# A change to a kernel

A Trainium2 kernel in raw Bass. Each change is traced through the code before it is run; then its result is given, and at the end why.

## The inputs

From the reference program:

~~~python
kernel_name = 'mk_gnn_ffn_d2_gnn_r8_6c7230'
~~~

The reference program's inputs, by name, type and shape:

~~~text
x: float32 [3750, 256]
src: int32 [60000]
dst: int32 [60000]
edge_attr_20: float32 [60000, 20]
edge_type_8: int32 [60000]
L0_gnn_conv_weights: float32 [8, 4, 256, 64]
L0_gnn_attn_l: float32 [8, 4, 64]
L0_gnn_attn_r: float32 [8, 4, 64]
L0_gnn_h_bias: float32 [256]
L0_ffn_sW1: float32 [256, 256]
L0_ffn_sb1: float32 [256]
L0_ffn_sW2: float32 [256, 128]
L0_ffn_sb2: float32 [128]
L0_ffn_sW3: float32 [128, 256]
L0_ffn_sb3: float32 [256]
L0_ffn_eW1: float32 [4, 256, 128]
L0_ffn_eb1: float32 [4, 128]
L0_ffn_eW2: float32 [4, 128, 64]
L0_ffn_eb2: float32 [4, 64]
L0_ffn_eW3: float32 [4, 64, 256]
L0_ffn_eb3: float32 [4, 256]
L0_ffn_gW: float32 [256, 4]
L0_ffn_gb: float32 [4]
L1_gnn_Wf1: float32 [20, 256]
L1_gnn_bf1: float32 [256]
L1_gnn_Wf2: float32 [256, 256]
L1_gnn_bf2: float32 [256]
L1_gnn_Wu1: float32 [256, 256]
L1_gnn_bu1: float32 [256]
L1_gnn_Wu2: float32 [256, 256]
L1_gnn_bu2: float32 [256]
L1_gnn_gamma: float32 [256]
L1_gnn_beta: float32 [256]
L1_ffn_gate_w: float32 [256, 16]
L1_ffn_gate_b: float32 [16]
L1_ffn_w1: float32 [16, 256, 512]
L1_ffn_w2: float32 [16, 256, 512]
L1_ffn_w3: float32 [16, 512, 256]
~~~

## The kernel

This version passes the check below. Parts that the changes do not touch are left out, as marked.

~~~python
from contextlib import ExitStack
import concourse.bass as bass
from concourse import mybir
ALU = mybir.AluOpType
ACT = mybir.ActivationFunctionType
AX = mybir.AxisListType
F32 = mybir.dt.float32
BF16 = mybir.dt.bfloat16
U16 = mybir.dt.uint16
I32 = mybir.dt.int32
P = 128
NODES, D = 3750, 256
NT = -(-NODES // P)
TAIL = NODES - (NT - 1) * P
PADN = NT * P
# ... lines 16 to 19 left out
K = 4
ET = 588
TS = ET + -(-EJ // P)
# ... lines 23 to 25 left out
assert 0 < EV <= EJ and (EDGES + NT * (K * P - 1)) // (K * P) <= ET // K and ET % (3 * K) == 0
LATE = 152
COLS0 = 32, 32, 187, EJ - LATE - 251
COLS1 = 71, ET // K - 4, 30, 10, EJ - (ET // K - 4) - 40 - 71 - 59, 59
assert sum(COLS0) + LATE == EJ == sum(COLS1)
RELS, HEADS, HD = 8, 4, 64
FW = D + HEADS
# ... lines 33 to 35 left out
MT = 74
assert (2 * NODES + EX1 * (P - 1)) // P <= MT
RAMP = 640
# ... lines 39 to 44 stand in the diff
    def __enter__(self):
        self.ctx.__enter__()
        return self
# ... lines 48 to 54 left out
    def sb(self, name, shape, dt=F32):
        return self.ctx.enter_context(self.nc.sbuf_tensor(f"{self.name}_{name}", shape, dt))
    def ps(self, name, shape, dt=F32):
        return self.ctx.enter_context(self.nc.psum_tensor(f"{self.name}_{name}", shape, dt))
    def sem(self, name):
        self.sems.append(self.nc.alloc_semaphore(name=f"{self.name}_{name}"))
        return self.sems[-1]
# ... lines 62 to 66 left out
        self.eng, self.sem, self.n = eng, sem, 0
# ... lines 68 to 71 left out
def bcast(ap, dims):
    return bass.AP(ap.tensor, ap.offset, [list(ap.ap[0])] + [list(d) for d in dims])
# ... lines 74 to 77 left out
        self.eng, self.sem, self.start, self.n = eng, sem, start, 0
# ... lines 79 to 84 left out
def wait_positive(eng, sem, n):
    if not isinstance(n, int) or n > 0:
        eng.wait_ge(sem, n)
def keep_apart(eng):
    eng.nop(nofuse=True)
def flat(ap, pattern="p a b -> p (a b)"):
    return ap.rearrange(pattern)
# ... lines 92 to 101 left out
def constants(nc, c, a, x_res, dst, src, typ, dst_loaded, src_loaded):
    with Stage(nc, "const") as s:
        made, dv, edged, placed = s.sem("made"), s.sem("dv"), s.sem("edged"), s.sem("placed")
# ... lines 105 to 113 left out
        def _(pool):
            nc.gpsimd.memset(x_res[:, NT - 1, :], 0.0).then_inc(made, 1)
            nc.gpsimd.iota(ramp_i[:, :], pattern=[[1, RAMP]], base=0, channel_multiplier=0).then_inc(made, 1)
            nc.gpsimd.memset(c["ident"][:, :], 0.0).then_inc(made, 1)
            nc.gpsimd.memset(c["before"][:, :], 1.0).then_inc(made, 1)
            nc.gpsimd.memset(c["upto"][:, :], 1.0).then_inc(made, 1)
            nc.gpsimd.memset(c["beyond"][:, :], 1.0).then_inc(made, 1)
            pool.wait_ge(made, 6)
            nc.gpsimd.affine_select(out=c["ident"][:, :], in_=c["ident"][:, :], compare_op=ALU.not_equal, fill=1.0,
                                    base=0, pattern=[[-1, P]], channel_multiplier=1).then_inc(made, 1)
            nc.gpsimd.affine_select(out=c["before"][:, :], in_=c["before"][:, :], compare_op=ALU.is_gt, fill=0.0,
                                    base=0, pattern=[[1, P]], channel_multiplier=-1).then_inc(made, 1)
            nc.gpsimd.affine_select(out=c["beyond"][:, :], in_=c["beyond"][:, :], compare_op=ALU.is_ge, fill=0.0,
# ... lines 127 to 130 left out
        def _(dve):
            nc.vector.memset(dst[96:P, EV:EJ], PADN).then_inc(edged, 1)
            nc.vector.memset(src[96:P, EV:EJ], PADN).then_inc(edged, 1)
            nc.vector.memset(typ[96:P, EV:EJ], 0).then_inc(edged, 1)
            nc.vector.memset(c["place"][:, :], 0.0).then_inc(placed, 1)
            dve.wait_ge(placed, 1)
            nc.vector.memset(c["place"][:, NT - 1:NT], 1.0).then_inc(dv, 1)
# ... lines 138 to 144 stand in the diff
            nc.vector.tensor_copy(c["beforeb"][:, :], c["before"][:, :]).then_inc(dv, 1)
            for q in range(3):
                nc.vector.tensor_copy(c["thrice"][32 * q:32 * q + 32, :], c["ident"][32 * q:32 * q + 32, 32 * q:32 * q + 32]).then_inc(dv, 1)
def positions(nc, name, c, n_part, n_free, bins, bin_f, pos_f, lane_f, tile_f, tile_bin, group=1, side=None):
# ... lines 149 to 151 left out
    with Stage(nc, name) as s:
# ... lines 153 to 160 left out
        dv, pe_s = s.sem("dv"), s.sem("pe")
# ... lines 162 to 165 left out
        before = c["before"]
# ... lines 167 to 171 left out
        def _(pe):
            pe.wait_ge(counted, 1)
            nc.tensor.matmul(pp[0:bins, 0, 0:1], cnt[q, :], c["ones"][q, 0:1], start=True, stop=True).then_inc(pe_s, 1)
# ... lines 175 to 180 left out
            nc.tensor.matmul(pp[0:1, 3, :], c["ones"][0:bins, 0:1], reached[:, :], start=True, stop=True).then_inc(pe_s, 1)
# ... lines 182 to 243 left out
def layer_norm(nc, name, c, x_res, xnT, table=None, add=False, side=None, fill=None, gate=None, stats=None, between=None, ahead=None):
    SL, BEHIND = 5, 2
    assert NT % SL == 0
    with Stage(nc, name) as s:
# ... lines 248 to 251 left out
        dv, seen, var_ready, std_ready = s.sem("dv"), s.sem("seen"), s.sem("var_ready"), s.sem("std_ready")
        row_ready, turned, copied, added = s.sem("row_ready"), s.sem("turned_done"), s.sem("copied"), s.sem("added")
# ... lines 254 to 264 left out
        def _(dve):
            v = nc.vector
            if stats is None:
                with dve.Fori(0, NT) as t:
                    v.bn_stats(flat(st[:, bass.ds(t, 1), :]), flat(x_res[:, bass.ds(t, 1), :])).then_inc(seen, 1)
# ... lines 270 to 281 left out
            def normalise(t, i, u):
                wait_positive(dve, turned, t - SL + 1)
# ... lines 284 to 288 left out
                v.tensor_scalar(row[u][:, :], x, rstd[:, bass.ds(t, 1)], shift[:, bass.ds(t, 1)], ALU.mult, ALU.add).then_inc(row_ready, 1)
# ... lines 290 to 299 left out
        def _(act):
            act.wait_ge(var_ready, 1)
            nc.scalar.activation(t0[:, :], var[:, :], ACT.Sqrt, bias=c["ln_eps"][:, 0:1]).then_inc(std_ready, 1)
            def keep(t, i, u):
                act.wait_ge(turned, t + 1)
                nc.scalar.activation(xnT[:, :, bass.ds(t * P, P)], pst[u][:, :, :], ACT.Copy).then_inc(copied, 1)
            tiles(act, keep)
        @block.tensor
        def _(pe):
            def turn(t, i, u):
# ... lines 310 to 312 left out
                    ins = nc.tensor.transpose(pst[u][:, h, :], row[u][:, h * P:(h + 1) * P], c["ident"][:, :])
                ins.then_inc(turned, 1)
# ... lines 315 to 359 left out
def rank(nc, name, c, binb, bins, tiles, stride, addr_i, tile_bin, group, busy=None, side=None, keep=None):
    SIZE = group * P
    shift = SIZE.bit_length() - 1
    SLOTS = 4
    with Stage(nc, name) as s:
        mask = s.sb("mask", [P, bins, EJ], BF16)
        total, incl, base, rest = (s.sb(n, [bins, EJ]) for n in ("total", "incl", "base", "rest"))
        middle, parts = s.sb("middle", [bins, EJ], BF16), s.sb("parts", [96, EJ], BF16)
# ... lines 368 to 374 left out
        dv, masked, totalled, rounded, ended = (s.sem(n) for n in ("dv", "masked", "totalled", "rounded", "ended"))
# ... lines 376 to 381 left out
        def _(pe):
# ... lines 383 to 404 left out
            nc.tensor.matmul(ptiles[0:1, :], c["ones"][0:bins, 0:1], reached[:, :], start=True, stop=True).then_inc(counted, 1)
        @block.vector
        def _(dve):
# ... lines 408 to 410 left out
            for b in range(bins):
                v.tensor_scalar(mask[:, b, :], binb.out[:, :], float(b), None, ALU.is_equal).then_inc(masked, 1)
# ... lines 413 to 460 left out
def edge_records(nc, c, a, x_res, dst, src, typ, dst_loaded, src_loaded, rec0, rec1, empty1, addr0, addr1, bins0, bins1, table0, late):
    with Stage(nc, "keys") as k:
        empty0 = k.sb("empty0", [P, ET // TABLE0_PARTS, W0])
# ... lines 464 to 466 left out
        def fill(s):
            cleared, filled, zeroed = s.sem("cleared"), s.sem("filled"), s.sem("zeroed")
            def programs(block):
                @block.gpsimd
                def _(pool):
                    nc.gpsimd.memset(attr[96:P, EV:EJ, :], 0.0).then_inc(zeroed, 1)
                    pool.wait_ge(zeroed, 1)
                    nc.gpsimd.memset(empty0[:, :, :], 0.0).then_inc(cleared, 1)
# ... lines 475 to 481 stand in the diff
                @block.sync
                def _(sp):
                    sp.wait_ge(cleared, 3)
                    rows0 = table0.rearrange("(p t) w -> p t w", p=P)[:, 0:ET, :].rearrange("p (i t) w -> p i t w", i=TABLE0_PARTS)
                    for i in range(TABLE0_PARTS):
                        sp.dma_start(rows0[:, i], empty0[:, :, :]).then_inc(filled, 16)
                    sp.dma_start(x_res[:, 0:NT - 1, :], a["x"][0:(NT - 1) * P, :].rearrange("(t p) d -> p t d", p=P)).then_inc(x_loaded, 16)
                    sp.dma_start(x_res[0:TAIL, NT - 1, :], a["x"][(NT - 1) * P:NODES, :]).then_inc(x_loaded, 16)
# ... lines 490 to 493 left out
        def send(s):
            sender = Sender(nc, s, table0, rec0, addr0, 0, COLS0[0])
            kept = s.sem("attr_kept")
            def programs(block):
# ... lines 498 to 501 left out
                def _(act):
                    act.wait_ge(attr_loaded, 48)
                    nc.scalar.activation(rec1[:, :, 0:NG], attr[:, :, :], ACT.Copy).then_inc(kept, 1)
# ... lines 505 to 534 left out
def place_edges(nc, c, late, placed, stored, side, more):
# ... lines 536 to 538 left out
    with Stage(nc, "place0") as s:
        lane_is = [s.sb(f"lane_is{u}", [P, C, P]) for u in range(2)]
        tile_is = [s.sb(f"tile_is{u}", [P, C, ET]) for u in range(2)]
        whole, part, source, none = s.sb("whole", [P, ET], I32), s.sb("part", [P, ET], I32), s.sb("source", [P, ET]), s.sb("none", [P, ET])
        found = s.ps("found", [P, 1024])
        dv, marked, summed = (s.sem(n) for n in ("dv", "marked", "summed"))
# ... lines 545 to 556 left out
        def _(pe):
            for j in chunks:
                for i in range(C):
                    first, last = j + i == 0, j * C + i == LATE - 1
                    pe.wait_ge(marked, j * (C + 1) + i + 2)
                    for lo, hi in ((0, 512), (512, ET)):
                        ins = nc.tensor.matmul(found[:, lo:hi], lane_is[j % 2][:, i, :], tile_is[j % 2][:, i, lo:hi], start=first, stop=last)
                ins.then_inc(summed, 1)
        @block.vector
        def _(dve):
            v, do = nc.vector, Chain(dve, dv)
            for j in chunks:
                u, cols = j % 2, slice(j * C, (j + 1) * C)
                wait_positive(dve, summed, j - 1)
                v.tensor_tensor(lane_is[u][:, :, :], bcast(c["ramp"][:, 0:P], [[0, C], [1, P]]),
                                late.lane[:, cols].unsqueeze(2).broadcast_to([P, C, P]), ALU.is_equal).then_inc(marked, 1)
                for i in range(C):
                    e = j * C + i
                    v.tensor_scalar(tile_is[u][:, i, :], c["ramp"][:, 0:ET], late.tile[:, e:e + 1], late.value[:, e:e + 1],
# ... lines 576 to 582 stand in the diff
            do(v.tensor_scalar(part[:, :], whole[:, :], 7, None, ALU.bitwise_and))
            do(v.tensor_copy(placed[:, :, 2], part[:, :]))
            do(v.tensor_scalar(whole[:, :], whole[:, :], 3, None, ALU.logical_shift_right))
            do(v.tensor_copy(source[:, :], whole[:, :]))
            do(v.scalar_tensor_tensor(out=source[:, :], in0=placed[:, :, 2], scalar=float(PADN), in1=source[:, :], op0=ALU.mult, op1=ALU.add))
            do(v.tensor_tensor(placed[:, :, 0], source[:, :], none[:, :], ALU.add))
class ProjectionWeights:
    def __init__(self, nc, s, a):
        self.nc, self.a = nc, a
        self.w, self.wr = s.sb("w", [P, 2, RELS, FW]), s.sb("wr", [P, 2, RELS * HEADS])
        self.al, self.ar = s.sb("al", [P, RELS, D]), s.sb("ar", [P, RELS, D])
        self.prod = s.sb("prod", [P, RELS * D])
        self.w_loaded, self.a_loaded, self.made = s.sem("w_loaded"), s.sem("a_loaded"), s.sem("w_made")
    def load(self, sp):
        cw = self.a["L0_gnn_conv_weights"].rearrange("r h (c p) d -> c p r h d", p=P)
        for k in range(2):
            for r in range(RELS):
                sp.dma_start(self.w[:, k, r, 0:D].rearrange("p (h d) -> p h d", h=HEADS), cw[k, :, r]).then_inc(self.w_loaded, 16)
        for t, name in ((self.al, "L0_gnn_attn_l"), (self.ar, "L0_gnn_attn_r")):
            sp.dma_start(flat(t[:, :, :]), rows(self.a[name].rearrange("r h d -> (r h d)"))).then_inc(self.a_loaded, 16)
    STEPS = 8
    def make(self, dve, n):
        v = self.nc.vector
        k, vec, dest = [(0, self.al, self.w[:, 0, :, D:FW]), (0, self.ar, self.wr[:, 0, :].rearrange("p (r h) -> p r h", r=RELS)),
                        (1, self.al, self.w[:, 1, :, D:FW]), (1, self.ar, self.wr[:, 1, :].rearrange("p (r h) -> p r h", r=RELS))][n // 2]
        if n == 0:
            dve.wait_ge(self.w_loaded, 16 * 2 * RELS)
            dve.wait_ge(self.a_loaded, 32)
        wait_positive(dve, self.made, n)
        if n % 2 == 0:
            v.tensor_tensor(self.prod[:, :].rearrange("p (r f) -> p r f", r=RELS), self.w[:, k, :, 0:D], vec[:, :, :], ALU.mult).then_inc(self.made, 1)
        else:
            v.tensor_reduce(dest, self.prod[:, :].rearrange("p (r h d) -> p r h d", r=RELS, h=HEADS), AX.X, ALU.add).then_inc(self.made, 1)
def project(nc, m, xnT, er, feat, out, stored, send_side):
    w, wr = m.w, m.wr
    with Stage(nc, "proj") as s:
        xs = [s.sb(f"xs{u}", [P, 2, P]) for u in range(2)]
        ps = [s.ps(f"ps{r}", [P, 512]) for r in range(7)]
# ... lines 621 to 633 stand in the diff
                    keep_apart(sp)
# ... lines 635 to 643 stand in the diff
                    wait_positive(dve, stored[u], i * 16)
                    for r in range(ON_ACT, RELS):
                        dve.wait_ge(mm, t * RELS + r + 1)
                        v.tensor_copy(out[u][:, r, :], ps[r % 7][:, 0:FW]).then_inc(ev_v, 1)
                    dve.wait_ge(er_done, t + 1)
                    v.tensor_copy(flat(er[:, bass.ds(t, 1), :]), pe_er[:, 0:RELS * HEADS]).then_inc(ev_v, 1)
# ... lines 650 to 653 left out
        def _(act):
            def take(t, u):
                nc.scalar.activation(xs[u][:, :, :], xnT[:, :, bass.ds(t * P, P)], ACT.Copy).then_inc(xs_ready, 1)
            def tile(t, u, i, last=False):
# ... lines 658 to 661 left out
                for r in range(ON_ACT):
                    act.wait_ge(mm, t * RELS + r + 1)
                    nc.scalar.activation(out[u][:, r, :], ps[r][:, 0:FW], ACT.Copy).then_inc(ev_a, 1)
# ... lines 665 to 673 left out
        def _(pe):
            def tile(t, u, first=False):
                pe.wait_ge(xs_ready, t + 1)
                for r in range(RELS):
                    if r == RELS - 1:
                        pe.wait_ge(ev_a, t * ON_ACT + 1)
                    elif not first and r == 0:
                        pe.wait_ge(ev_v, (t - 1) * MOVES_V + RELS - ON_ACT)
# ... lines 682 to 702 left out
def attend(nc, c, a, er, acc, x_res, rec1, addr1, table0, table1, feat, bins0, placed, more):
    GROUPS, SLOTS, DEPTH = ET // K, 4, 4
# ... lines 705 to 707 left out
    ROWS = 2 * K * HEADS
    four = range(SLOTS)
    with Stage(nc, "att") as s:
        recs = s.sb("recs", [P, ET, W0])
        rowidx = s.sb("rowidx", [P, ET], I32)
        typ = s.sb("typ", [P, ET, RELS], BF16)
# ... lines 714 to 720 stand in the diff
        keep = [s.sb(f"keep{u}", [P, HEADS]) for u in four]
        f = [s.sb(f"f{u}", [P, K, HEADS, H1]) for u in range(2)]
        ert = s.sb("ert", [P, K, HEADS, RELS])
        ers, z = s.sb("ers", [P, K, HEADS]), s.sb("z", [P, K, HEADS])
        tmax, drop = s.sb("tmax", [P, HEADS]), s.sb("drop", [P, HEADS])
        mnew = [s.sb(f"mnew{u}", [P, HEADS]) for u in four]
        binf, fresh, reset = s.sb("binf", [1, GROUPS]), s.sb("fresh", [1, GROUPS]), s.sb("reset", [P, GROUPS])
        mparts = s.sb("mparts", [P, 2, HEADS], BF16)
        erparts = s.sb("erparts", [P, 3, NT, RELS * HEADS], BF16)
        rest = s.sb("rest", [P, NT, RELS * HEADS])
# ... lines 731 to 733 left out
        pmax = s.ps("pmax", [P, K, HEADS, P])
        pT, pE = s.ps("pT", [P, 1024], BF16), s.ps("pE", [ROWS, 1024], BF16)
        terms = s.ps("terms", [P, 2, K, 2 * RELS * HEADS])
        per, pme = terms[:, 0, :, :], terms[:, 1, :, :]
        psum = s.ps("psum", [P, 512])
        bias = s.sb("bias", [P, D])
# ... lines 740 to 746 stand in the diff
        fresh_ready, fresh_spread = s.sem("fresh_ready"), s.sem("fresh_spread")
        me_ready, keep_ready, below_ready, ex_ready = (s.sem(n) for n in ("me_ready", "keep_ready", "below_ready", "ex_ready"))
# ... lines 749 to 751 left out
        def in_steps(eng, step):
# ... lines 753 to 756 left out
            with eng.Fori(2, GROUPS // SLOTS) as i:
                for u in four:
# ... lines 759 to 766 left out
        def _(sp):
            sp.dma_start(recs[:, :, :], table0.rearrange("(p t) w -> p t w", p=P)[:, 0:ET, :]).then_inc(loaded, 16)
            sp.dma_start(bias[:, :], rows(a["L0_gnn_h_bias"])).then_inc(bias_loaded, 16)
            sp.wait_ge(loaded, 16)
        @block.gpsimd
        def _(pool):
# ... lines 773 to 775 left out
            for g in range(GROUPS):
# ... lines 777 to 780 left out
                for k in range(K):
                    nc.gpsimd.indirect_dma_start(
                        out=got[u][:, k, :], out_offset=None, in_=feat,
# ... lines 784 to 789 left out
            for u in four:
# ... lines 791 to 793 left out
        def _(dve):
            v, do = nc.vector, Chain(dve, ready)
            do(v.tensor_copy(erparts[:, 0], er[:, :, :]))
            do(v.tensor_tensor(rest[:, :, :], er[:, :, :], erparts[:, 0], ALU.subtract))
# ... lines 798 to 803 stand in the diff
                v.tensor_reduce(select[:, :], c["ident"][0:ROWS, 0:ROWS].rearrange("r (q k h) -> r k q h", q=2, k=K), AX.XY, ALU.add).then_inc(ready, 1)
            with_bins = Chain(dve, fresh_ready)
            v.memset(fresh[:, 0:1], 1.0)
# ... lines 807 to 809 left out
            v.tensor_tensor(x_res[:, :, :], x_res[:, :, :], bcast(bias[:, :], [[0, NT], [1, D]]), ALU.add).then_inc(ready, 1)
# ... lines 811 to 814 left out
            v.tensor_tensor(recs[:, :, 1:3], recs[:, :, 1:3], placed[:, :, 1:3], ALU.add).then_inc(merged, 1)
            dve.wait_ge(merged, 2)
            v.tensor_tensor(typ[:, :, :], bcast(c["ramp"][:, 0:RELS], [[0, ET], [1, RELS]]),
# ... lines 818 to 824 stand in the diff
                def running_maximum(out, done):
                    v.scalar_tensor_tensor(out=out, in0=mnew[s3][:, :], scalar=reset[:, bass.ds(g2, 1)], in1=tmax[:, :],
                                           op0=ALU.add, op1=ALU.max).then_inc(done, 1)
                if 1 in parts:
                    at = [spread_at(s1, q) for q in range(2)]
                    dve.wait_ge(er_ready, g1 + 1)
                    v.tensor_tensor(ert[:, :, :, :], per[:, :, 0:RELS * HEADS].rearrange("p k (r h) -> p k h r", r=RELS),
# ... lines 832 to 838 stand in the diff
                if 4 in parts:
                    bin4 = bin_of(dve, g4)
                if 1 in parts:
                    dve.wait_ge(picked, g1 + 1)
                    v.tensor_reduce(ers[:, :, :], ert[:, :, :, :], AX.X, ALU.add).then_inc(ers_ready, 1)
                if 3 in parts:
# ... lines 845 to 847 left out
                    v.tensor_tensor(f[(u - 3) % 2][:, 0:n, :, 0:HD], got[s3][:, 0:n, 0:D].rearrange("p k (h d) -> p k h d", h=HEADS),
                                    ex[:, 0:n, :].unsqueeze(3).broadcast_to([P, n, HEADS, HD]), ALU.mult).then_inc(f_ready, 1)
                if 1 in parts:
                    dve.wait_ge(got_s[s1], ((i + 1) if u else i) * 16 * K)
                    dve.wait_ge(ers_ready, g1 + 1)
                    v.tensor_tensor(z[:, :, :], ers[:, :, :], got[s1][:, :, D:FW], ALU.add).then_inc(z_ready, 1)
                if 4 in parts:
                    dve.wait_ge(sum_ready, g4 + 1)
                    dve.wait_ge(shrunk_ready, (g4 + 1) * HEADS)
                    v.tensor_tensor(flat(flat(acc[:, bass.ds(bin4, 1), :, :], "p a b c -> p a (b c)")), flat(shrunk[:, :, :]), psum[:, 0:HEADS * H1], ALU.add).then_inc(acc_done, 1)
                if 1 in parts:
                    dve.wait_ge(z_ready, g1 + 1)
                    v.scalar_tensor_tensor(out=e[s1][:, :, :], in0=z[:, :, :], scalar=SLOPE, in1=z[:, :, :], op0=ALU.mult, op1=ALU.max).then_inc(e_done, 1)
                if 2 in parts:
                    dve.wait_ge(max_ready, g2 + 1)
                    v.tensor_reduce(tmax[:, :], pmax[:, :, :, :].rearrange("p k h e -> p h k e"), AX.XY, ALU.max).then_inc(tmax_ready, 1)
                if 1 in parts:
                    dve.wait_ge(high, g1 + 1)
                    v.tensor_tensor(at[1], e[s1][:, :, :], at[0], ALU.subtract).then_inc(e_ready, 1)
# ... lines 867 to 882 left out
        def _(act):
            nc.scalar.activation(acc[:, :, :, :].rearrange("p t h f -> p t (h f)"), bcast(c["ramp"][:, 0:HEADS * H1], [[0, NT], [1, HEADS * H1]]),
                                 ACT.Copy, scale=0.0).then_inc(zeroed, 1)
            act.wait_ge(zeroed, 1)
            def step(t, i, u, parts):
                s1, s2, s3, s4 = ((u - d) % SLOTS for d in (1, 2, 3, 4))
                def products(k):
                    for h in range(HEADS):
                        nc.scalar.activation(f[(u - 3) % 2][:, k, h, 0:HD], got[s3][:, k, h * HD:(h + 1) * HD], ACT.Copy,
                                             scale=ex[:, k, h:h + 1]).then_inc(last_ready, 1)
                if 3 in parts:
# ... lines 894 to 897 left out
                    nc.scalar.activation(ex[:, :, :], below[:, :, :], ACT.Exp).then_inc(ex_ready, 1)
                    wait_positive(act, sum_ready, g - 1)
                    nc.scalar.activation(f[(u - 3) % 2][:, :, :, HD], below[:, :, :], ACT.Exp).then_inc(col_ready, 1)
# ... lines 901 to 911 stand in the diff
                if 1 in parts:
                    g = t - 1
                    act.wait_ge(e_done, g + 1)
                    wait_positive(act, spread_turned, g - 3)
                    nc.scalar.activation(spread_at(s1, 0), e[s1][:, :, :], ACT.Copy).then_inc(high, 1)
# ... lines 917 to 923 stand in the diff
                    wait_positive(act, acc_done, g)
                    act.wait_ge(keep_ready, g + 1)
                    for h in range(HEADS):
                        nc.scalar.activation(shrunk[:, h, :], flat(acc[:, bass.ds(bin3, 1), h, :]), ACT.Copy,
                                             scale=keep[s3][:, h:h + 1]).then_inc(shrunk_ready, 1)
                if 1 in parts:
                    g = t - 1
                    act.wait_ge(spread_turned, g + 1)
                    wait_positive(act, max_ready, g - 1)
                    nc.scalar.activation(flat(eT[(u - 1) % 2][:, :, :]), pE[:, 0:HEADS * P], ACT.Copy).then_inc(eT_ready, 1)
# ... lines 934 to 937 left out
                    nc.scalar.activation(keep[s2][:, :], drop[:, :], ACT.Exp).then_inc(keep_ready, 1)
            in_steps(act, step)
        @block.tensor
# ... lines 941 to 947 stand in the diff
                    for k in ks:
                        if k >= ON_DVE:
                            pe.wait_ge(last_ready, g * LAST + (k - ON_DVE + 1) * HEADS)
                        ins = nc.tensor.matmul(psum[:, 0:HEADS * H1], oh[s3][:, k, :], flat(f[(u - 3) % 2][:, k, :, :]), start=(k == 0), stop=(k == K - 1))
                    return ins
                if 3 in parts:
                    g = t - 3
                    wait_positive(pe, acc_done, g)
                    pe.wait_ge(col_ready, g + 1)
                    pe.wait_ge(f_ready, g + 1)
# ... lines 958 to 967 stand in the diff
                if 0 in parts:
                    pe.wait_ge(ohT_ready, t + 1)
                    wait_positive(pe, picked, t)
                    for k in range(K):
                        for n in range(3):
                            ins = nc.tensor.matmul(per[:, k, 0:RELS * HEADS], ohT[u][:, k, :], flat(erparts[:, n, bass.ds(bin0, 1), :]),
                                                   start=(n == 0), stop=(n == 2))
                    ins.then_inc(er_ready, 1)
                if 1 in parts:
# ... lines 977 to 979 left out
                    for h in range(HEADS):
                        ins = nc.tensor.transpose(pE[:, h * P:(h + 1) * P], spread[s1][:, h, :], c["identb"][:, :])
                    ins.then_inc(spread_turned, 1)
                if 2 in parts:
# ... lines 984 to 986 left out
                    for k in range(K):
                        for n in range(2):
                            ins = nc.tensor.matmul(pme[:, k, 0:HEADS], ohT[s2][:, k, :], mparts[:, n, :], start=(n == 0), stop=(n == 1))
# ... lines 990 to 992 left out
                if 1 in parts:
                    g = t - 1
# ... lines 995 to 1001 stand in the diff
                    ins.then_inc(max_ready, 1)
            in_steps(pe, step)
def make_consts(s):
# ... lines 1005 to 1011 stand in the diff
    with Stage(nc, "join") as s:
        rden = s.sb("rden", [P, NT, HEADS])
        dv = s.sem("dv")
        block = s.block()
        @block.vector
        def _(dve):
            v, do = nc.vector, Chain(dve, dv)
# ... lines 1019 to 1022 left out
            do(v.tensor_tensor(heads, heads, flat(rden[:, :, :]).unsqueeze(2).broadcast_to([P, NT * HEADS, HD]), ALU.mult))
            do(v.tensor_tensor(xh, xh, heads, ALU.add))
def route(nc, name, c, gate, mask, top, side=None):
    E = gate.experts
    with Stage(nc, name) as s:
        pr, score, down = s.sb("pr", [P, NT, E]), s.sb("score", [P, NT, E]), s.sb("down", [P, E])
        red = s.sb("red", [P, NT])
        shifted, powers, dv = (s.sem(k) for k in ("shifted", "powers", "dv"))
# ... lines 1031 to 1089 left out
def mixture(nc, c, m, xnT, x_res, mask, top, st, side):
    G, N = 3, 3 * P
# ... lines 1092 to 1094 left out
    with Stage(nc, "mixf") as s:
        gate = s.sb("gate", [P, NT, EX0])
        s1, s2 = s.sb("s1", [P, 2, N]), s.sb("s2", [P, N])
# ... lines 1098 to 1101 left out
        dv, biased, joined, seen = (s.sem(n) for n in ("dv", "biased", "joined", "seen"))
# ... lines 1103 to 1166 left out
        def _(act):
# ... lines 1168 to 1170 left out
            def group(i, first=False):
                for j in range(6):
# ... lines 1173 to 1175 left out
                    dest, bias = (s1[:, j, :], b1[:, j:j + 1]) if j < 2 else (h1[:, j - 2, :], eb1[:, j - 2:j - 1])
                    nc.scalar.activation(dest, banks[order1[j]][:, 0:N], ACT.Relu, bias=bias).then_inc(r1, 1)
                for j in range(5):
# ... lines 1179 to 1182 left out
                    if j == 0:
                        nc.scalar.activation(s2[:, :], bank[:, 0:N], ACT.Relu, bias=b2[:, 0:1]).then_inc(r2, 1)
                    else:
                        nc.scalar.activation(h2[0:64, j - 1, :], bank[0:64, 0:N], ACT.Relu, bias=eb2[:, j - 1:j]).then_inc(r2, 1)
# ... lines 1187 to 1190 left out
        def _(dve):
# ... lines 1192 to 1201 left out
            v.tensor_tensor(e3w[64:65, :, :], e3w[64:65, :, :], bcast(b3[64:65, :], [[0, EX0], [1, D]]), ALU.add).then_inc(joined, 1)
            def group(i):
                count = Steps(dve, added, i * G * 5)
                for t in range(G):
# ... lines 1206 to 1218 left out
                    v.bn_stats(flat(st[:, bass.ds(i * G + t, 1), :]), x).then_inc(seen, 1)
# ... lines 1220 to 1222 left out
def convolve(nc, c, a, agg, table1, xtab, bins1):
    GROUPS, SLOTS = ET1 // K, 3
    EARLY = 9
    N = K * P
    ROWS = 6 * NG
    with Stage(nc, "conv") as s:
        two, three = range(2), range(SLOTS)
# ... lines 1230 to 1240 left out
        oh = [s.sb(f"onehot{u}", [P, K, P]) for u in three]
        filt = s.sb("filt", [P, K, D])
        msg = [s.sb(f"msg{u}", [P, K, D]) for u in three]
        pT = s.ps("pT", [ROWS, N], BF16)
# ... lines 1245 to 1247 left out
        loaded, prep, w_cut, w_placed, dv = (s.sem(n) for n in ("loaded", "prep", "w_cut", "w_placed", "dv"))
        wf1_loaded, early_loaded, all_loaded = (s.sem(n) for n in ("wf1_loaded", "early_loaded", "all_loaded"))
        h_ready, attr_ready, turned, attrT_ready = (s.sem(n) for n in ("h_ready", "attr_ready", "turned", "attrT_ready"))
        layer1, act_ready, filtered, oh_ready = (s.sem(n) for n in ("layer1", "act_ready", "filtered", "oh_ready"))
# ... lines 1252 to 1292 left out
        def _(act):
            act.wait_ge(loaded, LOADED)
            act.wait_ge(early_loaded, 16)
            def step(t, i, u, parts):
                s1, s2 = (u - 1) % 3, (u - 2) % 3
# ... lines 1298 to 1314 left out
        def _(pe):
            pe.wait_ge(loaded, LOADED)
            pe.wait_ge(w_placed, 16 * 6)
            def step(t, i, u, parts):
                s1, s2, s3, s4 = ((u - d) % 3 for d in range(1, 5))
# ... lines 1320 to 1323 left out
                        ins = nc.tensor.transpose(pT[:, k * P:(k + 1) * P], flat(attr[s1][:, k, :, :, :], "p a b n -> p (a b n)"), c["identb"][:, :])
# ... lines 1325 to 1420 left out
def update(nc, c, a, agg, x_res, sums):
    G, N = NT // 3, 3 * P
    LEFT = NODES - (G - 1) * N
    with Stage(nc, "upd") as s:
        two = range(2)
# ... lines 1426 to 1431 left out
        scale, shift = s.sb("scale", [P, 2]), s.sb("shift", [P, 2])
# ... lines 1433 to 1438 left out
        loaded, dv = s.sem("loaded"), s.sem("dv")
        turned, copied, layer1, act1, layer2, kept = (s.sem(n) for n in ("turned", "copied", "layer1", "act1", "layer2", "kept"))
# ... lines 1441 to 1460 left out
                        ins = nc.tensor.transpose(pa[h][:, j * P:(j + 1) * P], agg[:, i * 3 + j, h * P:(h + 1) * P], c["ident"][:, :])
# ... lines 1462 to 1490 left out
                    ins = nc.tensor.transpose(back[t % 4][:, h * P:(h + 1) * P], col[i % 2][:, h, j * P:(j + 1) * P], c["ident"][:, :])
                ins.then_inc(returned, 1)
        @block.scalar
        def _(act):
# ... lines 1495 to 1499 left out
            def bend(i):
                for h in two:
                    act.wait_ge(layer1, i * 2 + h + 1)
                    wait_positive(act, layer2, (i - 1) * 2)
                    nc.scalar.activation(h1[i % 2][:, h, :], p1[h][:, 0:N], ACT.Silu, bias=b1[:, h:h + 1]).then_inc(act1, 1)
# ... lines 1505 to 1511 left out
            nc.scalar.activation(scale[:, :], mv[:, :, 1], ACT.Sqrt, bias=c["bn_eps"][:, 0:1]).then_inc(std_ready, 1)
            act.wait_ge(scale_ready, 1)
            for i in range(G):
                wait_positive(act, returned, (i - 1) * 3)
                for h in two:
                    nc.scalar.activation(col[i % 2][:, h, :], hT[:, h, i * N:(i + 1) * N], ACT.Identity,
                                         bias=shift[:, h:h + 1], scale=scale[:, h:h + 1]).then_inc(taken, 1)
# ... lines 1519 to 1551 left out
def routed(nc, c, a, mask, top, x_res, xtab, total):
    with Stage(nc, "rt") as S:
# ... lines 1554 to 1560 left out
        two = range(2)
# ... lines 1562 to 1570 left out
        with Stage(nc, "pick") as s:
            tmp, red = s.sb("tmp", [P, NT, EX1]), s.sb("red", [P, NT])
            dv, cleared = s.sem("dv"), s.sem("cleared")
            block = s.block()
            @block.gpsimd
            def _(pool):
                nc.gpsimd.iota(token[:, :], pattern=[[P, NT]], base=1, channel_multiplier=1).then_inc(cleared, 1)
            @block.sync
            def _(sp):
                sp.dma_start(total[0:(NT - 1) * P, :].rearrange("(t p) d -> p t d", p=P), x_res[:, 0:NT - 1, :]).then_inc(based, 16)
                sp.dma_start(total[(NT - 1) * P:NODES, :], x_res[0:TAIL, NT - 1, :]).then_inc(based, 16)
# ... lines 1582 to 1589 left out
                    do(v.scalar_tensor_tensor(out=last, in0=c["beyond"][:, :], scalar=100.0, in1=last, op0=ALU.mult, op1=ALU.add))
# ... lines 1591 to 1595 left out
        with Stage(nc, "place") as s:
# ... lines 1597 to 1602 left out
            id_f, none = s.sb("id_f", [P, MT]), s.sb("none", [P, MT])
            found = s.ps("found", [P, 2, MT])
            dv, numbered, tiled, marked, summed = (s.sem(n) for n in ("dv", "numbered", "tiled", "marked", "summed"))
# ... lines 1606 to 1623 left out
            def _(dve):
# ... lines 1625 to 1627 left out
                v.tensor_scalar(free_row[:, :], number[:, 0:1], float(NODES), None, ALU.add).then_inc(numbered, 1)
                for j in chunks:
# ... lines 1630 to 1634 left out
                    v.tensor_tensor(tile_is[u][:, :, :], bcast(c["ramp"][:, 0:MT], [[0, C], [1, MT]]), wide(tile_f[:, cols], MT), ALU.is_equal).then_inc(tiled, 1)
                    v.tensor_tensor(lane_is[u][:, :, :], bcast(c["ramp"][:, 0:P], [[0, C], [1, P]]), wide(lane_f[:, cols], P), ALU.is_equal).then_inc(marked, 1)
                    dve.wait_ge(tiled, j + 1)
                    v.tensor_tensor(parts[u][:, :, 0, :], tile_is[u][:, :, :], wide(number[:, lo:lo + C], MT), ALU.mult).then_inc(marked, 1)
                    v.tensor_tensor(parts[u][:, :, 1, :], tile_is[u][:, :, :], wide(top[k][:, lo:lo + C], MT), ALU.mult).then_inc(marked, 1)
# ... lines 1640 to 1647 left out
        with Stage(nc, "moe") as s:
# ... lines 1649 to 1652 left out
            pT = s.ps("pT", [P, 2, P])
# ... lines 1654 to 1657 left out
            turned, xT_ready, up, gate_ready, hid_ready, down = (
                s.sem(n) for n in ("turned", "xT_ready", "up", "gate_ready", "hid_ready", "down"))
# ... lines 1660 to 1688 left out
            def _(pool):
                BEHIND = 4
                pool.wait_ge(based, 32)
                for t in range(MT + BEHIND):
                    if t < MT:
                        if t >= 2:
                            pool.wait_ge(turned, t - 1)
# ... lines 1696 to 1717 left out
            def _(pe):
                def step(i, u, parts):
                    t, w = i * 2 + u, 1 - u
                    if 0 in parts:
# ... lines 1722 to 1725 left out
                            ins = nc.tensor.transpose(pT[:, h, :], got[u][:, h * P:(h + 1) * P], c["ident"][:, :])
                        ins.then_inc(turned, 1)
# ... lines 1728 to 1748 left out
            def _(act):
                def step(i, u, parts):
                    t, w = i * 2 + u, 1 - u
                    if 0 in parts:
                        act.wait_ge(turned, t + 1)
                        if 2 in parts:
                            act.wait_ge(up, t - 1)
                        nc.scalar.activation(xT[u][:, :, :], pT[:, :, :], ACT.Copy).then_inc(xT_ready, 1)
# ... lines 1757 to 1761 left out
                    if 2 in parts:
                        act.wait_ge(down, t - 1)
                        wait_positive(act, added, (t - 3) * 16)
                        nc.scalar.activation(y[u][:, :], p3[u][:, :], ACT.Copy, scale=weights[:, bass.ds(t - 2, 1)]).then_inc(y_ready[u], 1)
                in_steps(act, step)
            @block.vector
            def _(dve):
                def step(i, u, parts):
                    t, w = i * 2 + u, 1 - u
                    if 1 in parts:
# ... lines 1772 to 1774 left out
                        nc.vector.tensor_tensor(hid[w][:, :], gatev[:, :], p2[w][:, :], ALU.mult).then_inc(hid_ready, 1)
                in_steps(dve, step)
def store(nc, total, out):
    with Stage(nc, "store") as s:
        stored = s.sem("stored")
        block = s.block()
        @block.sync
        def _(sp):
# ... lines 1783 to 1789 stand in the diff
    xtab2 = nc.dram_tensor("xtab2", (PADN, D), F32).ap()
    total = nc.dram_tensor("total", (NODES + P, D), F32).ap()
    with Stage(nc, "all") as S:
# ... lines 1793 to 1795 left out
        with Stage(nc, "recs1") as R:
# ... lines 1797 to 1800 left out
            with Stage(nc, "l0") as L:
                er = L.sb("er", [P, NT, RELS * HEADS])
                placed = L.sb("placed", [P, ET, 3])
# ... lines 1804 to 1877 left out
~~~

## The check

Each version is built for the chip and then run in the instruction-level simulator with its race detector on. The run must end, and the outputs must be finite and agree with the reference within bounds. A version can fail by a data race, a semaphore race, a deadlock, NaN or inf, wrong values, a read of memory that it has not written, or a refusal by the build. The simulator fills memory that was never written with NaN and refuses most reads of bytes that still belong to an earlier tile.

## Change 1, to the kernel above

~~~diff
--- before.py
+++ after.py
@@ -39,6 +39,7 @@
 assert ET <= RAMP
 LN_EPS, BN_EPS, SLOPE = 1e-5, 1e-5, 0.2
 BIG = float(2.0 ** 100)
+NOWHERE = RELS * PADN
 class Stage:
     def __init__(self, nc, name):
         self.nc, self.name, self.ctx, self.sems, self.open = nc, name, ExitStack(), [], None
@@ -138,7 +139,6 @@
             nc.vector.memset(c["ones"][:, :], 1.0).then_inc(dv, 1)
             nc.vector.memset(c["ln_eps"][:, :], LN_EPS).then_inc(dv, 1)
             nc.vector.memset(c["bn_eps"][:, :], BN_EPS).then_inc(dv, 1)
-            nc.vector.memset(c["minus_big"][:, :], -BIG).then_inc(dv, 1)
             dve.wait_ge(made, 10)
             nc.vector.tensor_copy(c["ramp"][:, :], ramp_i[:, :]).then_inc(dv, 1)
             nc.vector.tensor_copy(c["identb"][:, :], c["ident"][:, :]).then_inc(dv, 1)
@@ -475,7 +475,7 @@
                     nc.gpsimd.memset(empty1[:, :, :], 0.0).then_inc(zeroed, 1)
                     nc.gpsimd.memset(rec1[:, :, NG + 2:W1], 0.0).then_inc(zeroed, 1)
                     pool.wait_ge(cleared, 1)
-                    nc.gpsimd.memset(empty0[:, :, 0:1], float(NODES)).then_inc(cleared, 1)
+                    nc.gpsimd.memset(empty0[:, :, 0:1], float(NOWHERE)).then_inc(cleared, 1)
                     nc.gpsimd.memset(empty0[:, :, 1:2], -1.0).then_inc(cleared, 1)
                     pool.wait_ge(zeroed, 3)
                     nc.gpsimd.memset(empty1[:, :, NG + 1:NG + 2], -1.0).then_inc(zeroed, 1)
@@ -576,7 +576,7 @@
                                     ALU.is_equal, ALU.mult).then_inc(marked, 1)
             dve.wait_ge(summed, len(chunks))
             do(v.tensor_copy(whole[:, :], found[:, 0:ET]))
-            do(v.tensor_scalar(none[:, :], found[:, 0:ET], 0.5, -float(NODES), ALU.is_gt, ALU.mult))
+            do(v.tensor_scalar(none[:, :], found[:, 0:ET], 0.5, -float(NOWHERE), ALU.is_gt, ALU.mult))
             do(v.tensor_scalar(part[:, :], whole[:, :], 255, None, ALU.bitwise_and))
             do(v.tensor_copy(placed[:, :, 1], part[:, :]))
             do(v.tensor_scalar(whole[:, :], whole[:, :], 8, None, ALU.logical_shift_right))
@@ -621,13 +621,16 @@
         pe_er = s.ps("er", [P, 512])
         xs_ready = s.sem("xs_ready")
         mm, er_done, ev_a, ev_v = s.sem("multiplied"), s.sem("er_done"), s.sem("moved_act"), s.sem("moved_dve")
+        nowhere, made_up, nowhere_stored = s.sb("nowhere", [1, FW]), s.sem("made_up"), s.sem("nowhere_stored")
         send = send_side(s)
         block = s.block()
         ON_ACT = 5
         MOVES_V = RELS - ON_ACT + 1
         @block.sync
         def _(sp):
-            fv = feat.rearrange("(r t p) f -> t p r f", r=RELS, p=P)
+            sp.wait_ge(made_up, 2)
+            sp.dma_start(feat[NOWHERE:NOWHERE + 1, :], nowhere[:, :]).then_inc(nowhere_stored, 16)
+            fv = feat[0:RELS * PADN, :].rearrange("(r t p) f -> t p r f", r=RELS, p=P)
             with sp.Fori(0, NT // 2) as i:
                 for u in range(2):
                     sp.wait_ge(ev_a, (i * 2 + u + 1) * ON_ACT)
@@ -635,9 +638,12 @@
                     sp.wait_ge(ev_v, (i * 2 + u + 1) * MOVES_V)
                     keep_apart(sp)
                     sp.dma_start(fv[bass.ds(i * 2 + u, 1)].rearrange("a p r f -> (a p) r f"), out[u][:, :, :]).then_inc(stored[u], 16)
+            sp.wait_ge(nowhere_stored, 16)
         @block.vector
         def _(dve):
             v = nc.vector
+            v.memset(nowhere[:, 0:D], 0.0).then_inc(made_up, 1)
+            v.memset(nowhere[:, D:FW], -BIG).then_inc(made_up, 1)
             def tiles(i):
                 for u in range(2):
                     t = i * 2 + u
@@ -714,7 +720,8 @@
         got = [s.sb(f"got{u}", [P, K, FW]) for u in four]
         oh = [s.sb(f"onehot{u}", [P, K, P]) for u in four]
         ohT = [s.sb(f"onehotT{u}", [P, K, P], BF16) for u in four]
-        away = [s.sb(f"away{u}", [P, K, P], BF16) for u in four]
+        oh_halves = [t[:, :, :].bitcast(BF16).rearrange("p k (n two) -> p k n two", two=2)[:, :, :, 1] for t in oh]
+        apart = s.sb("apart", [P, P], BF16)
         e = [s.sb(f"e{u}", [P, K, HEADS]) for u in four]
         spread = [s.sb(f"spread{u}", [P, HEADS, ROWS], BF16) for u in four]
         eT = [s.sb(f"eT{u}", [ROWS, HEADS, P], BF16) for u in range(2)]
@@ -740,7 +747,7 @@
         loaded, prep, ready, bias_loaded, zeroed, merged = (s.sem(n) for n in ("loaded", "prep", "ready", "bias_loaded", "zeroed", "merged"))
         got_s = [s.sem(f"got_s{u}") for u in four]
         sent = [s.sem(f"sent{u}") for u in four]
-        oh_ready, away_ready, turned, ohT_ready, er_ready = (s.sem(n) for n in ("oh_ready", "away_ready", "turned", "ohT_ready", "er_ready"))
+        oh_ready, turned, ohT_ready, er_ready = (s.sem(n) for n in ("oh_ready", "turned", "ohT_ready", "er_ready"))
         picked, ers_ready, z_ready, e_done, high, e_ready = (s.sem(n) for n in ("picked", "ers_ready", "z_ready", "e_done", "high", "e_ready"))
         spread_turned, eT_ready, max_ready, tmax_ready = (s.sem(n) for n in ("spread_turned", "eT_ready", "max_ready", "tmax_ready"))
         mnew_ready, drop_ready, m_high, m_ready = (s.sem(n) for n in ("mnew_ready", "drop_ready", "m_high", "m_ready"))
@@ -798,6 +805,7 @@
             do(v.tensor_copy(erparts[:, 1], rest[:, :, :]))
             v.tensor_tensor(erparts[:, 2], rest[:, :, :], erparts[:, 1], ALU.subtract).then_inc(ready, 1)
             v.memset(mnew[3][:, :], 0.0).then_inc(ready, 1)
+            v.tensor_scalar(apart[:, :], c["ident"][:, :], -1.0, BIG, ALU.add, ALU.mult).then_inc(ready, 1)
             for u in four:
                 v.memset(spread[u][:, :, :], 0.0).then_inc(ready, 1)
             with nc.allow_low_precision("ones and zeros"):
@@ -818,7 +826,7 @@
                             recs[:, :, 2].unsqueeze(2).broadcast_to([P, ET, RELS]), ALU.is_equal).then_inc(ready, 1)
             dve.wait_ge(fresh_spread, 1)
             v.tensor_scalar(reset[:, :], psum[:, 0:GROUPS], -BIG, None, ALU.mult).then_inc(ready, 1)
-            dve.wait_ge(ready, 13)
+            dve.wait_ge(ready, 14)
             def step(t, i, u, parts):
                 s1, s2, s3, s4 = ((u - d) % SLOTS for d in (1, 2, 3, 4))
                 g1, g2, g3, g4 = (t - d for d in (1, 2, 3, 4))
@@ -832,7 +840,6 @@
                                     typ[:, bass.ds(g1 * K, K), :].unsqueeze(2).broadcast_to([P, K, HEADS, RELS]), ALU.mult).then_inc(picked, 1)
                 if 0 in parts:
                     wait_positive(dve, sum_ready, t - 3)
-                    wait_positive(dve, away_ready, t - 3)
                     dest = recs[:, bass.ds(t * K, K), 1]
                     v.tensor_tensor(oh[u][:, :, :], bcast(c["ramp"][:, 0:P], [[0, K], [1, P]]),
                                     dest.unsqueeze(2).broadcast_to([P, K, P]), ALU.is_equal).then_inc(oh_ready, 1)
@@ -901,11 +908,6 @@
                     act.wait_ge(ex_ready, g + 1)
                     act.wait_ge(got_s[s3], ((i + 1) if u == 3 else i) * 16 * K)
                     products(ON_DVE)
-                if 0 in parts:
-                    act.wait_ge(oh_ready, t + 1)
-                    wait_positive(act, max_ready, t - 3)
-                    wait_positive(act, turned, t - 3)
-                    nc.scalar.activation(away[u][:, :, :], oh[u][:, :, :], ACT.Identity, bias=c["minus_big"][:, 0:1], scale=BIG).then_inc(away_ready, 1)
                 if 3 in parts:
                     for k in range(ON_DVE + 1, K):
                         products(k)
@@ -917,7 +919,7 @@
                 if 0 in parts:
                     act.wait_ge(turned, t + 1)
                     wait_positive(act, me_ready, t - 3)
-                    nc.scalar.activation(flat(ohT[u][:, :, :]), pT[:, 0:K * P], ACT.Identity, bias=c["ones"][:, 0:1], scale=1.0 / BIG).then_inc(ohT_ready, 1)
+                    nc.scalar.activation(flat(ohT[u][:, :, :]), pT[:, 0:K * P], ACT.Copy).then_inc(ohT_ready, 1)
                 if 3 in parts:
                     g = t - 3
                     bin3 = bin_of(act, g)
@@ -941,7 +943,7 @@
         def _(pe):
             pe.wait_ge(fresh_ready, 2)
             nc.tensor.matmul(psum[:, 0:GROUPS], c["ones"][0:1, 0:P], fresh[:, :], start=True, stop=True).then_inc(fresh_spread, 1)
-            pe.wait_ge(ready, 13)
+            pe.wait_ge(ready, 14)
             def step(t, i, u, parts):
                 s1, s2, s3 = ((u - d) % SLOTS for d in (1, 2, 3))
                 def sums(g, ks):
@@ -958,10 +960,10 @@
                     sums(g, range(ON_DVE))
                 if 0 in parts:
                     bin0 = bin_of(pe, t)
-                    pe.wait_ge(away_ready, t + 1)
+                    pe.wait_ge(oh_ready, t + 1)
                     wait_positive(pe, ohT_ready, t)
                     for k in range(K):
-                        ins = nc.tensor.transpose(pT[:, k * P:(k + 1) * P], away[u][:, k, :], c["identb"][:, :])
+                        ins = nc.tensor.transpose(pT[:, k * P:(k + 1) * P], oh_halves[u][:, k, :], c["identb"][:, :])
                     ins.then_inc(turned, 1)
                 if 3 in parts:
                     sums(t - 3, [ON_DVE])
@@ -995,7 +997,7 @@
                     pe.wait_ge(eT_ready, g + 1)
                     wait_positive(pe, tmax_ready, g)
                     for k in range(K):
-                        nc.tensor.matmul(pmax[:, k, :, :], away[s1][:, k, :], bcast(c["identb"][:, :], [[0, HEADS], [1, P]]),
+                        nc.tensor.matmul(pmax[:, k, :, :], apart[:, :], ohT[s1][:, k, :].unsqueeze(1).broadcast_to([P, HEADS, P]),
                                          start=True, stop=False)
                         ins = nc.tensor.matmul(pmax[:, k, :, :], select[:, k:k + 1].broadcast_to([ROWS, P]), eT[(u - 1) % 2][:, :, :],
                                                start=False, stop=True)
@@ -1005,7 +1007,7 @@
     return {
         "ident": s.sb("ident", [P, P]), "identb": s.sb("identb", [P, P], BF16), "ramp": s.sb("ramp", [P, RAMP]),
         "before": s.sb("before", [P, P]), "upto": s.sb("upto", [P, P]), "ones": s.sb("ones", [P, P]),
-        "beyond": s.sb("beyond", [P, 1]), "ln_eps": s.sb("ln_eps", [P, 1]), "bn_eps": s.sb("bn_eps", [P, 1]), "minus_big": s.sb("minus_big", [P, 1]),
+        "beyond": s.sb("beyond", [P, 1]), "ln_eps": s.sb("ln_eps", [P, 1]), "bn_eps": s.sb("bn_eps", [P, 1]),
         "beforeb": s.sb("beforeb", [P, P], BF16), "place": s.sb("place", [P, 2 * NT], BF16), "thrice": s.sb("thrice", [96, 32], BF16),
     }
 def join_attention(nc, acc, x_res):
@@ -1783,7 +1785,7 @@
             sp.dma_start(out.rearrange("(p t) d -> p (t d)", p=NODES // NT), total[0:NODES, :].rearrange("(p t) d -> p (t d)", p=NODES // NT)).then_inc(stored, 16)
             sp.wait_ge(stored, 16)
 def graph_layers(nc, a, out):
-    feat = nc.dram_tensor("feat", (RELS * PADN, FW), F32).ap()
+    feat = nc.dram_tensor("feat", (RELS * PADN + 1, FW), F32).ap()
     table0 = nc.dram_tensor("table0", (P * TS, W0), F32).ap()
     table1 = nc.dram_tensor("table1", (P * TS1, W1), F32).ap()
     xtab = nc.dram_tensor("xtab", (PADN, D), F32).ap()
~~~

### Trace

1. The hunks in order.
- Constants: `NOWHERE = RELS * PADN` = 8 × 3840 = 30720 (NT = 30).
- `constants`: the `minus_big` memset and one `dv` increment go.
- `fill`: column 0 of `empty0` becomes 30720.
- `place_edges`: `none` is scaled by -30720.
- `project`: new SBUF `nowhere` [1, 260], semaphores `made_up` and `nowhere_stored`, a store into `feat[30720]`, and `fv` cut to rows 0:30720.
- `attend` buffers: `away` (four of [P, 4, 128] bf16) goes; `oh_halves` (a bf16 view of `oh`) and `apart` [P, P] come.
- `attend` semaphores: `away_ready` goes, and the total of `ready` rises from 13 to 14.
- DVE/ACT/PE steps: the `away` pass and its waits go, `ohT` becomes a plain copy, transposes read `oh_halves`, and the `pmax` matmul takes `apart` and `ohT`.
- `make_consts` drops `minus_big`; `feat` gains one row.

2. `constants`. The only printed readers of `minus_big` were the removed memset and the removed ACT line. Only increments of `dv` are printed here. A wait on `dv` in the lines left out cannot be judged; no printed one depends on the removed increment.

3. Record values. An empty slot has column 0 = 30720, column 1 = -1. A late edge adds `source + none`, with `none` = -30720 where `found` > 0.5, so 30720 + source - 30720 = source, exact in fp32. Where nothing is found, source is 0 and none is 0, leaving 30720. Are fill and correction still paired? Yes, both use `NOWHERE`.

4. The new feat row. `feat` has 30721 rows, so index 30720 is its last. The order is `v.memset(nowhere[:, 0:D], 0.0)` and `v.memset(nowhere[:, D:FW], -BIG)`, each incrementing `made_up`, then `sp.wait_ge(made_up, 2)`, then the DMA. The two memsets cover 0:256 and 256:260, so all 260 elements are written, and a count of 2 needs both. Does the store overlap the tile stores? `fv` covers rows 0..30719 only. Does it land before the gathers? `sp.wait_ge(nowhere_stored, 16)` waits for the full count, which the Trainium skill gives as the point when all data has landed; SP cannot finish this stage's program before that, and `attend` is a later stage. The remaining arguments of the indirect gather are left out, so any limit on the index is not seen; the printed `in_=feat` has the row.

5. Space. `nowhere` adds 1040 B per partition in the projection stage; the total there cannot be formed. `attend` loses 4 × 1024 B and gains 256 B.

6. `oh_halves`. `oh` is fp32 [P, 4, 128]; as bf16 it is [P, 4, 256], split into (n, 2), index 1. Is index 1 the right half? 1.0 is 0x3F800000; its upper half, 0x3F80, lies at byte 2 and is bf16 1.0, and 0.0 gives 0. The view starts on a 2-byte boundary, which is the alignment bf16 needs, and steps 2 elements along the partition. Input, identity and `pT` are all bf16, and the output is unit step over even runs, which meets the skill's conditions for narrow transposes. `ohT` then copies 0/1 directly, the same values as away/BIG + 1.

7. `apart` and `ready`. Increments on `ready`: `erparts[:, 0]` 1, `rest` 2, `erparts[:, 1]` 3, `erparts[:, 2]` 4, `mnew` 5, `apart` 6, four spreads 10, `select` 11, the `x_res` bias 12, `typ` 13, `reset` 14. Both `wait_ge(ready, 14)` agree. The old sum is 13, so no unseen increment is needed. `apart` is (ident - 1) × 2^100, that is 0 on the diagonal and -2^100 elsewhere, both exact in bf16. PE reads it only after `pe.wait_ge(ready, 14)`.

8. `pmax` algebra. out[j, h, e] = sum over p of apart[p, j] × ohT[p, e]. For a real edge this is 0 at j = its lane and -BIG elsewhere, as before. For an empty slot, `ohT`'s column is zero, so the mask is 0 in all lanes. Does that slot then win the maximum? Its `got` heads are -BIG and `ers` is 0, so z = -BIG and e = max(-0.2·BIG, -BIG) = -0.2·BIG. Every lane sees -0.2·BIG, below any real score. The high and low bf16 parts are finite. Shapes: the moving operand is 4 × 128 = 512 columns and `pmax[:, k]` is one bank.

9. Running maximum with that value. A lane with no edge yet holds about -BIG, or about -0.2·BIG once an empty slot has been met; when a later real score e takes over, the drop is about -0.2·BIG or lower and keep is 0 on a zero sum. At a fresh bin the old maximum has -BIG added; tmax is at least about -BIG, so values stay near 2^100, far under fp32's limit. A fresh bin with no empties could go from -0.2·BIG to -BIG; the drop's formula is left out, but the old code already met a lane going from an ordinary maximum to -BIG, which has the same sign and is larger. For an empty slot the lane maximum picked by `ohT` is 0, so below = -0.2·BIG and exp gives 0; f = 0. No product meets inf.

10. Lifetimes. `oh[u]` at t = 4 rewrites group 0 after `sum_ready` ≥ 1; group 0's transposes precede its sums on PE, and matmuls complete in program order by the skill. ACT no longer reads `oh`, so dropping the DVE wait on `away_ready` loses nothing. `ohT[u]` at t = 4: ACT waits `me_ready` ≥ 1. The new `pmax` read of group 0 is at step 1, group 0's `pme` matmul at step 2, so the read is already finished. At t = 10 the wait is 7, covering group 6, with the same order.

11. Read after write for `pmax`. At step t it reads `ohT[s1]` of group t-1; PE waited `ohT_ready` ≥ t for the er matmuls at step t-1. At t = 146 (GROUPS = 147) the last full step waits 147; at t = 147 the pmax for group 146 follows. `pT` at t waits `ohT_ready` ≥ t, so the copy of group t-1 is out; ACT waits `turned` ≥ t+1.

12. Did the removed ACT waits (`oh_ready`, `max_ready` t-3, `turned` t-3) protect other buffers? `eT` has its own `max_ready` g-1, `spread` its `spread_turned` g-3, f's last column `sum_ready` g-1, and `shrunk` `acc_done` g. PE's wait on `oh_ready` t+1 is met by DVE, whose part 0 needs only `sum_ready` t-3, so no cycle is added.

13. The riskiest new access is `pmax`'s read of `ohT` beside ACT's rewrite; `wait_positive(act, me_ready, t - 3)` closes it through PE order. The riskiest value, the unmasked empty slot, is closed by `v.memset(nowhere[:, D:FW], -BIG)`. What stays unseen is projection-stage space and the gather's limit. The forecast is a pass.

Verdict before the run: it passes the check (chance of passing: 86 in 100).

### Result

The version passed the check.

## Why change 1 passed

A near version failed with a semaphore race:

~~~text
SemaphoreRace: Pool (I-2472) clears semaphore 113:proj_nowhere_stored from 16 to 0 but is not ordered after these increments of it, which may then land after it:
  SP (I-1454) (incremented it to 16)
~~~

From that version to this one:

~~~diff
--- before.py
+++ after.py
@@ -639,4 +639,5 @@
                     keep_apart(sp)
                     sp.dma_start(fv[bass.ds(i * 2 + u, 1)].rearrange("a p r f -> (a p) r f"), out[u][:, :, :]).then_inc(stored[u], 16)
+            sp.wait_ge(nowhere_stored, 16)
         @block.vector
         def _(dve):
~~~

The easiest place to break is the new store `sp.dma_start(feat[NOWHERE:NOWHERE + 1, :], nowhere[:, :]).then_inc(nowhere_stored, 16)`. Its start is safe: both memsets increment `made_up`, and SP waits for 2. Its end needs a wait as well. The store is issued before the tile loop, and nothing in that loop waits on `nowhere_stored`.

The line that keeps it right is `sp.wait_ge(nowhere_stored, 16)` after the loop. The two versions differ only in that line. Without it the checker reports that Pool (I-2472) clears `proj_nowhere_stored` from 16 to 0, not ordered after SP's increment (I-1454, likely this store). The count had reached 16 in that run; what was missing was the order.

The rule that decides comes from the message: a clear must be ordered after every earlier increment of the semaphore. The code that clears is in left-out lines. The DMA page adds why place on a queue cannot replace the wait: completion is not FIFO per issuing engine, and only the full 16 means the data has landed. So the same wait also has the extra `feat` row landed before SP leaves the stage. What either version does on a chip was not run.

The trace in hindsight. The forecast was right. Step 4 decided it, but only partly: it quoted the final wait and used it for the gather's data, and never asked about the semaphore being cleared, which is what the near version fails on.

Two steps contain false words. Step 2 counts "the removed memset" among the "readers" of `minus_big`; it writes it, and the printed reader is the ACT line. Step 12 says DVE's part 0 "needs only `sum_ready` t-3"; earlier in the same DVE step stands `dve.wait_ge(er_ready, g1 + 1)`, a count of t, given by PE in step t-1, so there is still no cycle.

Step 9 rests on left-out lines for `below` and `drop`, and step 10 for the increment of `me_ready`. The pass settles projection space, and shows, in the simulator, no failure from the gather of row 30720.

To carry over. When a change adds a DMA with its own semaphore inside a stage, check that some engine waits for its full count before the stage ends, both for the data and for the clear of that semaphore.
